# A change to a kernel

A Trainium2 kernel in raw Bass. Each change is traced through the code before it is run; then its result is given, and at the end why.

## The inputs

The reference program's inputs, by name, type and shape:

~~~text
x: float32 [4, 512, 512]
ctx_512: float32 [4, 512, 128]
L0_attn_Wq: float32 [512, 1024]
L0_attn_Wk: float32 [512, 1024]
L0_attn_Wv: float32 [512, 2048]
L0_attn_Wg: float32 [512, 2048]
L0_attn_Ws: float32 [512, 1024]
L0_attn_Wo: float32 [2048, 512]
L0_attn_g_norm_weight: float32 [128]
L0_ffn_gate_w: float32 [1408, 512]
L0_ffn_up_w: float32 [1408, 512]
L0_ffn_down_w: float32 [512, 1408]
L0_ffn_gate_s: float32 [1408]
L0_ffn_up_s: float32 [1408]
L0_ffn_down_s: float32 [512]
~~~

## The kernel

This version passes the check below. Parts that the changes do not touch are left out, as marked.

~~~python
import math
import concourse.bass as bass
from concourse import mybir
from contextlib import ExitStack
F32 = mybir.dt.float32
F32R = mybir.dt.float32r
ALU = mybir.AluOpType
ACT = mybir.ActivationFunctionType
AX = mybir.AxisListType
P = 128
B = 4
T = 512
D = 512
KT = D // P
TT = T // P
NTT = B * TT
# ... lines 17 to 25 left out
S, K, VG, Q = 0, 1, 2, 6
# ... lines 27 to 36 left out
def wait(eng, sem, value):
    if isinstance(value, int) and value <= 0:
        return
    eng.wait_ge(sem, value)
# ... lines 41 to 45 left out
class Norm:
    def __init__(self, ctx, nc, name, acc, slots):
        self.nc, self.acc = nc, acc
        self.stats = ctx.enter_context(nc.sbuf_tensor(name + "_stats", [P, slots, TT, 6], F32))
# ... lines 50 to 62 left out
        self.done = ctx.enter_context(nc.semaphore(name + "_done"))
# ... lines 64 to 67 left out
    def rows(self, b, t):
        return self.acc[:, bass.ds(b * TT + t, 1), :].rearrange("p o d -> p (o d)")
    def statistics(self, b, slot, tiles=range(TT)):
        for t in tiles:
            done = self.nc.vector.bn_stats(self.stats[:, slot, t, :], self.rows(b, t))
            if t == TT - 1:
                done.then_inc(self.stats_ready, 1)
# ... lines 75 to 78 left out
    def inverse_deviation(self, pool, slot, turn):
        nc = self.nc
        pool.wait_ge(self.mv_ready, turn + 1)
        nc.gpsimd.tensor_tensor(self.rstd[:, slot, :], self.mv[:, slot, :, 1], self.eps[:, :], ALU.add)\
            .then_inc(self.var_ready, 1)
        pool.wait_ge(self.var_ready, turn + 1)
        nc.gpsimd.tensor_tensor(self.rstd[:, slot, :], self.rstd[:, slot, :], self.minus_half[:, :], ALU.pow)\
            .then_inc(self.rstd_ready, 1)
    def shifts(self, pool, slot, turn):
        pool.wait_ge(self.rstd_ready, turn + 1)
# ... lines 89 to 97 left out
    def apply(self, engine, b, slot, turn, tiles=range(TT), on=None):
        if 0 in tiles:
            engine.wait_ge(self.rstd_ready, turn + 1)
        for t in tiles:
            a = self.rows(b, t)
            (on or self.nc.vector).tensor_scalar(a, a, self.mv[:, slot, t, 0:1], self.rstd[:, slot, t:t + 1],
                                         ALU.subtract, ALU.mult).then_inc(self.done, 1)
def layer_program(nc, x, ctx_in, Wq, Wk, Wv, Wg, Ws, Wo, gw, gate_w, up_w, down_w, gate_s, up_s, down_s, out,
                  acc, ident, norm):
    with ExitStack() as ctx:
        place = {}
        def sb(name, shape, dt=F32):
            place[name] = (nc.sbuf_base + 31) // 32 * 32
            return ctx.enter_context(nc.sbuf_tensor("a_" + name, shape, dt))
        def over(name, old, shape):
            return nc.alloc_sbuf_tensor_at("x_" + name, shape, F32, offset=place[old])
        def sem(name):
            return ctx.enter_context(nc.semaphore("a_" + name))
        xT_hi = sb("xT_hi", [P, KT, B * T], F32R)
        xT_lo = sb("xT_lo", [P, KT, B * T], F32R)
        raw_qks = sb("raw_qks", [P, KT, 3, P])
        raw_wo = raw_qks[:, :, :, :].rearrange("p k w c -> p (k w c)")[:, 0:2 * D].rearrange("p (k c) -> p k c", k=2)
        raw_vg = sb("raw_vg", [P, KT, 2, 2 * DV])
        vg_raw = raw_vg[:, :, :, :].rearrange("p k w c -> p k (w c)")
        qks_hi = sb("qks_hi", [P, KT, 3, P], F32R)
        qks_lo = sb("qks_lo", [P, KT, 3, P], F32R)
        vg_hi = sb("vg_hi", [P, KT, 4 * DV], F32R)
        vg_lo = sb("vg_lo", [P, KT, 4 * DV], F32R)
        wo_hi = sb("wo_hi", [P, 2, D], F32R)
        wo_lo = sb("wo_lo", [P, 2, D], F32R)
        queries = sb("queries", [P, T])
        keys = sb("keys", [P, T])
        key_rows = sb("key_rows", [P, TT - 1, P])
        keys_turn = sb("keys_turn", [P, 4, TT - 1, 32])
        e_turn = sb("e_turn", [P, 4, TT, 32])
        key_state = sb("key_state", [P, TT - 1, DK])
        eT = sb("eT", [P, 2, T])
        e = sb("e", [P, TT, P])
        rz = sb("rz", [P, T])
        state = sb("state", [P, TT - 1, DV])
        v = sb("v", [P, 2, TT, 2 * DV])
        gate = sb("gate", [P, 2, TT, 2 * DV])
        causal = sb("causal", [P, 2, T])
        og = sb("og", [P, 2 * TT, DV])
        flat = sb("flat", [P, 2 * T])
        okn = flat[:, 0:T]
        wT = okn
        pv = flat[:, T:2 * T].rearrange("p (g m) -> p g m", m=DK)
# ... lines 146 to 151 stand in the diff
        rowsum = sb("rowsum", [P, 2 * TT])
        rs = sb("rs", [P, 2 * TT])
        ss = sb("ss", [P, 2 * TT])
        f1 = sb("f1", [P, 2 * TT])
        f2 = sb("f2", [P, 2 * TT])
        eps = sb("eps", [P, 2 * TT])
        minus_half = sb("minus_half", [P, 2 * TT])
        zero = nc.alloc_sbuf_tensor_at("a_zero", [P, 1, 1], F32, offset=SBUF_LAST)
        ps = ctx.enter_context(nc.psum_tensor("a_ps", [P, 8, 512], F32))
        pj = [ps[:, 0, :], ps[:, 1, :]]
        ch = [ps[:, 2, :], ps[:, 3, :]]
        tb = ps[:, 4, :]
        okb = ps[:, 5, :]
        ob = [ps[:, 6, :], ps[:, 7, :]]
        HALF = [slice(0, DK), slice(DK, P)]
        def x_bank(b, k):
            return ch[k % 2] if b == B - 1 else (ch + ob)[k]
        first_x_in = [sem(f"first_x_in{half}") for half in range(2)]
        x_in = [sem(f"x_in{b}") for b in range(B)]
        gw_in = sem("gw_in")
        gw_ready = sem("gw_ready")
        zeroed = sem("zeroed")
        const_ready = sem("const_ready")
        xt_done = sem("xt_done")
        xhi_ready = sem("xhi_ready")
        xlo_ready = sem("xlo_ready")
        raw_s_in = sem("raw_s_in")
        raw_qk_in = sem("raw_qk_in")
        raw_vg_in = sem("raw_vg_in")
        raw_wo_in = sem("raw_wo_in")
        s_hi_ready = sem("s_hi_ready")
        k_hi_ready = sem("k_hi_ready")
        q_hi_ready = sem("q_hi_ready")
        first_vg_hi = sem("first_vg_hi")
        first_vg_lo = sem("first_vg_lo")
        vg_hi_ready = sem("vg_hi_ready")
        wo_hi_ready = sem("wo_hi_ready")
        s_ready = sem("s_ready")
        k_ready = sem("k_ready")
        q_ready = sem("q_ready")
        vg_ready = sem("vg_ready")
        wo_ready = sem("wo_ready")
        proj_done = sem("proj_done")
        scores_done = sem("scores_done")
        key_states_done = sem("key_states_done")
        keysT_done = sem("keysT_done")
        diag_done = sem("diag_done")
        states_done = sem("states_done")
        oT_done = sem("oT_done")
        wo_done = sem("wo_done")
        okT_done = sem("okT_done")
        ok_done = sem("ok_done")
        pvT_done = sem("pvT_done")
        o_done = sem("o_done")
        e_done = sem("e_done")
        queries_kept = sem("queries_kept")
        keys_kept = sem("keys_kept")
# ... lines 209 to 216 stand in the diff
        oThi_ready = sem("oThi_ready")
        pv_ready = sem("pv_ready")
        sq_done = sem("sq_done")
        e_ready = sem("e_ready")
        clip_done = sem("clip_done")
        gate_ready = sem("gate_ready")
        scan_done = sem("scan_done")
        rz_ready = sem("rz_ready")
        scores_masked = sem("scores_masked")
        key_state_ready = sem("key_state_ready")
        diag_masked = sem("diag_masked")
        state_ready = sem("state_ready")
        oTlo_ready = sem("oTlo_ready")
        added = sem("added")
        okn_ready = sem("okn_ready")
        mx_ready = sem("mx_ready")
        sub_ready = sem("sub_ready")
        sum_ready = sem("sum_ready")
        rs_ready = sem("rs_ready")
        wT_ready = sem("wT_ready")
        og_ready = sem("og_ready")
# ... lines 238 to 244 stand in the diff
        FIRST_ORDER = (S, VG, VG + 1, VG + 2, VG + 3, K, Q)
        def turn_of(m, i):
            return i if m else FIRST_ORDER.index(i)
        def at(n, k):
            return isinstance(n, int) and n == k
        rows_in = [sem(f"rows_in{i}") for i in range(2)]
        keys_in = [sem(f"keys_in{i}") for i in range(2)]
        cleared = sem("cleared")
        values_const = sem("values_const")
        values_ready = sem("values_ready")
        ops_hi = sem("ops_hi")
        ops_ready = sem("ops_ready")
        opsT_done = sem("opsT_done")
        opsT_ready = sem("opsT_ready")
        keys_in_place = sem("keys_in_place")
        max_done = sem("max_done")
        max_read = sem("max_read")
        mhi_ready = sem("mhi_ready")
        mhl_ready = sem("mhl_ready")
        mT_done = sem("mT_done")
        mT_ready = sem("mT_ready")
        mrow_in = sem("mrow_in")
        score_done = [sem(f"score_done{par}") for par in range(2)]
        exp_done = [sem(f"exp_done{par}") for par in range(2)]
        av_done = sem("av_done")
        avs_ready = sem("avs_ready")
        avT_done = sem("avT_done")
        rec_ready = sem("rec_ready")
        avn_ready = sem("avn_ready")
        x_added = sem("x_added")
        words = raw_qks[:, :, :, :].rearrange("p k w c -> p (k w c)")
        kn = words[:, 0:1024].rearrange("p (b t g r) -> p b t g r", b=2, t=TT, g=2)
# ... lines 277 to 320 left out
        def norm_batch(turn):
            return turn % B
        def statistics_of(u):
            for turn, first_unit in NORM_UNIT.items():
                if u in (first_unit, first_unit + 1):
                    half = u - first_unit
                    return turn, (2 * half, 2 * half + 1)
            return None, ()
        def applied_in(u):
            return {first_unit + 1: turn for turn, first_unit in NORM_UNIT.items()}.get(u)
# ... lines 331 to 338 left out
        def f_sem(name):
            return ctx.enter_context(nc.semaphore("f_" + name))
# ... lines 341 to 425 left out
            for c in range(IC - 2):
                for b in range(B):
                    c1, b1 = (c, b + 1) if b < B - 1 else (c + 1, 0)
                    visit(c * B + b, c, b, c1, b1)
            for b in range(B):
                visit(PAIRED + 2 * b, IC - 2, b, LAST, b)
                visit(PAIRED + 2 * b + 1, LAST, b, IC - 2 if b < B - 1 else None, b + 1)
        block = ctx.enter_context(nc.Block())
        def load_s(sp, p):
            sp.dma_start(raw_qks[:, :, 0, :],
                         Ws[:, bass.ts(p, P)].rearrange("(k p) c -> p k c", p=P)).then_inc(raw_s_in, 16)
        def load_vgqk(sp, p):
            for w, m in enumerate((Wv, Wg)):
                sp.dma_start(raw_vg[:, :, w, :],
                             m[:, bass.ts(p, 2 * DV)].rearrange("(k p) c -> p k c", p=P)).then_inc(raw_vg_in, 16)
            for w, m in enumerate((Wq, Wk)):
                sp.dma_start(raw_qks[:, :, 1 + w, :],
                             m[:, bass.ts(p, P)].rearrange("(k p) c -> p k c", p=P)).then_inc(raw_qk_in, 16)
        def load_output(sp, p):
            sp.wait_ge(k_ready, p + 1)
            sp.wait_ge(q_ready, p + 1)
            sp.dma_start(raw_wo, Wo[bass.ts(p, 2 * DV), :].rearrange("(k p) c -> p k c", p=P)).then_inc(raw_wo_in, 16)
        @block.sync
        def _(sp):
            load_s(sp, 0)
            for half in range(2):
                sp.dma_start(acc[:, 2 * half:2 * half + 2, :],
                             x[0, 2 * P * half:2 * P * (half + 1)].rearrange("(t p) d -> p t d", p=P))\
                    .then_inc(first_x_in[half], 16)
            load_vgqk(sp, 0)
            for b in range(1, B):
                sp.dma_start(acc[:, TT * b:TT * (b + 1), :],
# ... lines 458 to 477 stand in the diff
                    row = ROWS * par + MAXROW
                    sp.dma_start(qs[q][row:row + 2, :, :].bitcast(F32),
                                 mT[8 * par:8 * par + 8, q % 2, :]).then_inc(mrow_in, 16)
            def get_rows(u, b, q):
                wait(sp, ops_ready, u - 1)
                wait(sp, values_ready, u - 1)
                if u == 3:
                    sp.wait_ge(norm.done, TT)
                if u >= 3:
                    sp.dma_start(xrows[:, q % 2, :, :], acc[:, bass.ds(b * TT, TT), P * q:P * (q + 1)])\
                        .then_inc(rows_in[q % 2], 16)
                sp.dma_start(krows[:, q % 2, :, :], ctx_rows[:, bass.ds(b * TT, TT), 2 * DH * q:2 * DH * (q + 1)])\
                    .then_inc(keys_in[q % 2], 16)
            def place_keys(u, q):
                sp.wait_ge(opsT_ready, TILES * u + 1)
                for g in range(2):
                    sp.dma_start(ks[q][1][HALF[1 - g], :].bitcast(F32), ks[q][0][HALF[g], :].bitcast(F32))\
                        .then_inc(keys_in_place, 16)
            ctx_rows = ctx_in.rearrange("b (t p) d -> p (b t) d", p=P)
            for n in range(NSTEP - 1):
                p, j = n // B + 1, n % B
                if n == NSTEP - 3:
# ... lines 500 to 509 stand in the diff
                    load_s(sp, p)
                    load_vgqk(sp, p)
                if j == 3 and p < PAIRS:
                    load_output(sp, p)
            get_rows(2, 0, 2)
            place_keys(1, 1)
            get_rows(3, 0, 3)
            put_max_rows(0, 0)
            def load(c):
                for q in range(4):
                    quarter = slice(32 * q, 32 * (q + 1))
                    sp.dma_start(raw_down[quarter, :, :],
                                 down_w[:, P * c + 32 * q:P * c + 32 * (q + 1)].rearrange("(g r) i -> r g i", r=32))\
                        .then_inc(raw_down_in, 16)
                for w, m in enumerate((gate_w, up_w)):
                    for q in range(4):
                        quarter = slice(32 * q, 32 * (q + 1))
                        for k in range(KT):
                            sp.dma_start(raw_gu[quarter, w, P * k:P * (k + 1)].rearrange("r (g h) -> r g h", h=32),
                                         m[bass.ts(c, P), P * k + 32 * q:P * k + 32 * (q + 1)]
                                         .rearrange("(g r) h -> r g h", r=32)).then_inc(raw_gu_in[w], 16)
            def load_first():
                sp.wait_ge(added, TT * NSTEP)
                for q in range(4):
                    sp.dma_start(ds[32 * q:32 * (q + 1), :], down_s.rearrange("(g r) -> r g", r=32),
                                 allow_slow_non_contiguous=True).then_inc(ds_in, 16)
                load(0)
                for scale, m in ((gs_half, gate_s), (us, up_s)):
                    sp.dma_start(scale[:, :], m.rearrange("(c p) -> p c", p=P),
                                 allow_slow_non_contiguous=True).then_inc(scales_in, 16)
            def body(b, first, last):
                if not last:
                    sp.wait_ge(norm.done, TT * (b + 2))
# ... lines 543 to 556 left out
            for b in range(B - 1):
                for half in range(2):
                    sp.wait_ge(norm.done, TT * (2 * B + b) + 2 * half + 2)
                    tiles = slice(TT * b + 2 * half, TT * b + 2 * half + 2)
                    sp.dma_start(out[b, 2 * P * half:2 * P * (half + 1)].rearrange("(t p) d -> p t d", p=P),
                                 acc[:, tiles, :]).then_inc(stored, 16)
# ... lines 563 to 567 left out
        def _(pool):
# ... lines 569 to 586 left out
            def operands(u, b, q):
                wait(pool, opsT_done, TILES * (u - 1))
                pool.wait_ge(keys_in[q % 2], 16 * (2 * b + q // 2 + 1))
                if u < 3:
                    pool.wait_ge(norm.done, TT)
                    rows = acc[:, 0:TT, P * q:P * (q + 1)]
# ... lines 593 to 718 left out
            def body(b, first, last):
                for q in range(4):
# ... lines 721 to 726 left out
                    turn = applied_in(u)
                    if turn is not None:
                        norm.inverse_deviation(pool, NORM_SLOT[turn], turn)
                        norm.apply(pool, norm_batch(turn), NORM_SLOT[turn], turn, on=nc.gpsimd)
# ... lines 731 to 791 left out
        def _(pe):
# ... lines 793 to 800 left out
            def max_scores(u, q, i, par):
# ... lines 802 to 806 left out
                turn = 2 * i + par
                if u == 0:
                    wait(pe, max_read, turn - 1)
                elif q > 0 or turn > 2:
                    pe.wait_ge(max_read, 32 * u + turn - 2)
                elif turn < 2:
                    pe.wait_ge(max_read, 32 * u + turn - 1)
# ... lines 814 to 861 left out
            def transpose_x(b, tiles):
                pe.wait_ge(x_in[b], 16)
                for k in tiles:
# ... lines 865 to 868 left out
                    transpose4(x_bank(b, k), [acc[:, TT * b + t, k * P:(k + 1) * P] for t in range(TT)])\
# ... lines 870 to 889 left out
                else:
                    pe.wait_ge(gate_ready, 4 * m + i - 3)
                if i == S:
                    pe.wait_ge(s_ready, pair + 1)
                if i == K:
                    pe.wait_ge(k_ready, pair + 1)
                if i == Q:
                    pe.wait_ge(q_ready, pair + 1)
                for k in range(KT):
                    if prologue and i == S:
                        pe.wait_ge(xlo_ready, k + 1)
                    if prologue and i == VG:
                        if k == KT - 1:
                            pe.wait_ge(vg_ready, 1)
                        else:
                            pe.wait_ge(first_vg_lo, k + 1)
                    if i in (S, Q, K):
                        w = (S, Q, K).index(i)
                        mm = mm3(pe, bank, (qks_hi[:, k, w, :], qks_lo[:, k, w, :]),
                                 (xT_hi[:, k, b * T:(b + 1) * T], xT_lo[:, k, b * T:(b + 1) * T]), k == 0, k == KT - 1)
                    else:
                        t = b * T + (i - VG) * P
                        mm = mm3(pe, bank, (xT_hi[:, k, t:t + P], xT_lo[:, k, t:t + P]),
                                 (vg_hi[:, k, :], vg_lo[:, k, :]), k == 0, k == KT - 1)
                mm.then_inc(proj_done, 1)
            def key_scores(n):
                pe.wait_ge(keys_kept, n + 1)
                pe.wait_ge(queries_kept, n + 1)
                wait(pe, diag_masked, n)
                for i in range(TT):
                    rows = slice(i * P, (i + 1) * P)
                    for h in range(2):
# ... lines 922 to 933 stand in the diff
                for i in range(TT - 1):
                    for h in range(2):
                        mm = pe.matmul(ch[0][HALF[h], i * DK:(i + 1) * DK], key_rows[:, i, DK * h:DK * (h + 1)],
                                       e[:, i, DK * h:DK * (h + 1)], start=True, stop=True)
                mm.then_inc(key_states_done, 1)
            def diagonals(n):
                for i in range(TT):
                    rows = slice(i * P, (i + 1) * P)
                    for h in range(2):
                        mm = pe.matmul(ch[h][:, rows], eT[HALF[h], n % 2, rows], wT[HALF[h], rows], start=True, stop=True)
                mm.then_inc(diag_done, 1)
            def states(n, j):
                pe.wait_ge(v_ready, 4 * n + 4)
                wait(pe, sub_ready, n)
                for i in range(TT - 1):
                    for h in range(2):
                        mm = pe.matmul(tb[HALF[h], i * P:(i + 1) * P], e[:, i, DK * h:DK * (h + 1)],
                                       v[:, j % 2, i, h * DV:(h + 1) * DV], start=True, stop=True)
                mm.then_inc(states_done, 1)
            def out_rows(n):
                wait(pe, ogs_ready, n)
                for h in range(2):
                    transpose4(ob[h], [og[:, 2 * t + h, :] for t in range(TT)]).then_inc(oT_done, 1)
            def project_out(n, pair, tiles):
                pe.wait_ge(wo_ready, pair + 1)
                wait(pe, oTlo_ready, 2 * n)
                for t in tiles:
                    if t >= 2:
                        wait(pe, added, 4 * (n - 1) + t - 1)
                    for h in range(2):
                        mm = mm3(pe, ob[t % 2], (oT_hi[:, h, t * P:(t + 1) * P], oT_lo[:, h, t * P:(t + 1) * P]),
                                 (wo_hi[:, h, :], wo_lo[:, h, :]), h == 0, h == 1)
                    mm.then_inc(wo_done, 1)
            def slots(n):
# ... lines 968 to 978 left out
                mm.then_inc(okT_done, 1)
# ... lines 980 to 1109 left out
            for half in range(2):
                pe.wait_ge(first_x_in[half], 16)
                for k in range(KT):
                    for t in (2 * half, 2 * half + 1):
                        mm = pe.transpose(x_bank(0, k)[:, t * P:(t + 1) * P], acc[:, t, k * P:(k + 1) * P], ident[:, :])
# ... lines 1115 to 1188 left out
            def f_transpose_x(b, tiles):
                if 0 in tiles:
                    pe.wait_ge(norm.done, TT * 2 * B)
                for k in tiles:
# ... lines 1193 to 1195 left out
                    for t in range(TT):
                        mm = pe.transpose(f_trb[k % 2][:, t * P:(t + 1) * P], acc[:, TT * b + t, k * P:(k + 1) * P],
                                          ident[:, :])
                    mm.then_inc(f_xt_done, 1)
            def first_transposes(g):
                if g == 0:
                    pe.wait_ge(max_read, 32 * UNITS)
                    pe.wait_ge(norm.done, TT * (2 * B - 1))
# ... lines 1204 to 1206 left out
                transpose4(first_bank(g), [acc[:, TT * b + t, k * P:(k + 1) * P] for t in range(TT)])\
                    .then_inc(f_xt_done, 1)
            def body(b, first, last):
                for q in range(4):
                    u = b * 4 + q
                    for s in range(16):
                        turns = [(u + ahead, (q + ahead) % 4, i, par) for ahead, i in max_turns(first, q, s)
                                 if not (last and q + ahead > 3) for par in range(2)]
                        for turn in turns[:1]:
                            max_scores(*turn)
                        scores(u, q, s)
                        for turn in turns[1:]:
                            max_scores(*turn)
# ... lines 1220 to 1244 left out
        def _(act):
            def copy_keys(u, q):
                act.wait_ge(opsT_done, TILES * u + 1)
                nc.scalar.copy(ks[q][0], operand_bank(u, 0)).then_inc(opsT_ready, 1)
            def copy_queries(u, q, i):
                act.wait_ge(opsT_done, TILES * u + i + 1)
                nc.scalar.copy(qs[q][:, i - 1, :], operand_bank(u, i)).then_inc(opsT_ready, 1)
            def copy_max(u, q):
                act.wait_ge(mT_done, u + 1)
                wait(act, mrow_in, 32 * (u - 1))
                nc.scalar.copy(mT[:, q % 2, :], max_rows_bank(u)[0:16, :]).then_inc(mT_ready, 1)
            def copy_weighted(u, g):
                act.wait_ge(av_done, 8 * u + 4 * g + 4)
                wait(act, avT_done, 2 * u + g - 1)
                nc.scalar.copy(avs[:, g, :], avb).then_inc(avs_ready, 1)
            def high_vg():
                act.wait_ge(raw_vg_in, 32)
                for k in range(KT):
                    nc.scalar.copy(vg_hi[:, k, :], vg_raw[:, k, :]).then_inc(vg_hi_ready if k == KT - 1 else first_vg_hi, 1)
            def high_x(b, tiles=range(KT)):
                for k in tiles:
                    act.wait_ge(xt_done, b * KT + k + 1)
                    nc.scalar.copy(xT_hi[:, k, b * T:(b + 1) * T], x_bank(b, k)).then_inc(xhi_ready, 1)
            def keep_keys(src, m):
                wait(act, keys_turned, m - 1)
                nc.scalar.copy(keys[:, :], src).then_inc(keys_kept, 1)
            def keep_queries(src):
                nc.scalar.copy(queries[:, :], src).then_inc(queries_kept, 1)
            def copy_key_rows(m):
                act.wait_ge(keysT_done, m + 1)
                nc.scalar.copy(key_rows[:, :, :].rearrange("p i c -> p (i c)"), okb[:, 0:(TT - 1) * P])\
                    .then_inc(key_rows_ready, 1)
            def copy_proj(m, i, b):
                act.wait_ge(proj_done, PROJ * m + turn_of(m, i) + 1)
                bank = pj[(b + turn_of(m, i)) % 2]
                if i == Q:
                    keep_queries(bank)
                elif i == K:
                    keep_keys(bank, m)
                elif i == S:
                    act.wait_ge(clip_done, m + 1)
                    nc.scalar.activation(eT[:, m % 2, :], eT[:, m % 2, :], ACT.Exp).then_inc(eT_ready, 1)
                else:
                    nc.scalar.copy(v[:, b % 2, i - VG, :], bank[:, 0:2 * DV]).then_inc(v_ready, 1)
                    wait(act, og_ready, 2 * (m - 1))
                    nc.scalar.activation(gate[:, b % 2, i - VG, :], bank[:, 2 * DV:4 * DV], ACT.Tanh,
                                         scale=0.5).then_inc(tanh_ready, 1)
            def copy_oT(n):
                for h in range(2):
# ... lines 1294 to 1299 stand in the diff
            def square_sums(n, half):
                ob = value_banks(n)
                if half:
                    act.wait_ge(og_ready, 2 * n + 1)
                else:
                    act.wait_ge(o_done, n + 1)
                for t in range(TT):
                    g = 2 * t + half
                    sq = nc.scalar.activation(squares[:, g, 0:DV], ob[half][:, t * P:(t + 1) * P], ACT.Square,
                                              scale=DV ** -0.5, accum_out=ss[:, g:g + 1])
                sq.then_inc(sq_done, 1)
            def step(n, p, j, first):
                b1 = (j + 1) % B
                def next_proj(*groups):
                    for i in groups:
                        copy_proj(n + 1, i, b1)
                if not first:
                    square_sums(n - 1, 1)
                into = n == NSTEP - 2
                next_proj(S, K, VG)
                act.wait_ge(sub_ready, n + 1)
                nc.scalar.activation(pv, pv, ACT.Exp, scale=QK_SCALE).then_inc(pv_ready, 1)
                if at(n, 0):
                    high_x(2)
                if at(n, 1):
                    high_x(3, (0, 1))
                next_proj(VG + 1)
                if into:
                    copy_keys(0, 0)
                if not first:
                    copy_oT(n)
# ... lines 1331 to 1342 stand in the diff
            def last_step(n):
                square_sums(n - 1, 1)
                act.wait_ge(sub_ready, n + 1)
                nc.scalar.activation(pv, pv, ACT.Exp, scale=QK_SCALE).then_inc(pv_ready, 1)
                copy_oT(n)
                square_sums(n, 0)
                square_sums(n, 1)
                copy_keys(1, 1)
                for i in range(1, TILES):
                    copy_queries(1, 1, i)
            high_x(0)
            high_vg()
            for i in FIRST_ORDER:
                copy_proj(0, i, 0)
                if i == VG + 1:
                    high_x(1)
            copy_e(0)
            copy_key_rows(0)
            act.wait_ge(gw_ready, 1)
            each_pair(act, step)
            last_step(NSTEP - 1)
            copy_oT(NSTEP)
            copy_max(0, 0)
            def body(b, first, last):
                for q in range(4):
                    u = b * 4 + q
                    more = not (last and q > 1)
                    for s in range(16):
                        if s == 2 and not (first and q == 0):
                            copy_weighted(u - 1, 1)
                        if s == 10:
                            copy_weighted(u, 0)
                        if s % 2 == 0:
# ... lines 1376 to 1390 left out
            def high_weights(c, w):
                if w < 2:
                    act.wait_ge(gu_turn_done, 2 * c + w + 1)
                    nc.scalar.copy(gu_his[:, spare(c), w, :], gu_turned[:, spare(c), w, :]).then_inc(gu_hi_ready, 1)
                else:
                    act.wait_ge(down_turn_done, c + 1)
                    nc.scalar.copy(down_his[:, spare(c), :], down_turned[:, spare(c), :]).then_inc(down_hi_ready, 1)
# ... lines 1398 to 1403 left out
            def high_h(v, b):
                act.wait_ge(h_ready, v + 1)
                wait(act, down_done, 4 * (v - 1))
                nc.scalar.copy(h_hi[:, side(v, b), :], hid[:, side(v, b), :]).then_inc(h_hi_ready, 1)
            def f_high_x(b):
                for k in range(KT):
                    act.wait_ge(f_xt_done, b * KT + k + 1)
                    nc.scalar.copy(xT_hi[:, k, b * T:(b + 1) * T], f_trb[k % 2]).then_inc(f_xhi_ready, 1)
            tanh(0, 0, 0)
            high_h(0, 0)
            def visit(v, c, b, c1, b1):
# ... lines 1415 to 1421 left out
                if paired(v) and c == LAST and b:
                    act.wait_ge(norm.shift_ready, b)
                    for t in range(TT):
                        norm.scaled(b - 1, b - 1, t).then_inc(norm.done, 1)
            each_visit(visit)
        @block.vector
        def _(dve):
# ... lines 1429 to 1443 left out
            def add(u, b, q, g):
                dve.wait_ge(avn_ready, 2 * u + g + 1)
                a = acc[:, bass.ds(b * TT, TT), P * q + 64 * g:P * q + 64 * (g + 1)]
# ... lines 1447 to 1476 left out
            def mask_scores(n):
                dve.wait_ge(scores_done, n + 1)
                for h in range(2):
                    nc.vector.tensor_tensor(causal[:, h, :].rearrange("p (i t) -> p i t", t=P),
                                            ch[h].rearrange("p (i t) -> p i t", t=P),
                                            mask[:, 0:1, :].broadcast_to([P, TT, P]), ALU.mult).then_inc(scores_masked, 1)
            def running_key_states(n):
                dve.wait_ge(key_states_done, n + 1)
                nc.vector.tensor_copy(key_state[:, 0, :], ch[0][:, 0:DK]).then_inc(key_state_ready, 1)
                for i in range(1, TT - 1):
                    dve.wait_ge(key_state_ready, 3 * n + i)
                    nc.vector.tensor_tensor(key_state[:, i, :], key_state[:, i - 1, :], ch[0][:, i * DK:(i + 1) * DK], ALU.add)\
                        .then_inc(key_state_ready, 1)
            def mask_diagonal_blocks(n):
                dve.wait_ge(diag_done, n + 1)
                for h in range(2):
                    masked_h = nc.vector.tensor_tensor(causal[:, h, 0:T].rearrange("p (i t) -> p i t", t=P),
                                                       ch[h].rearrange("p (i t) -> p i t", t=P),
                                                       mask[:, 0:1, :].broadcast_to([P, TT, P]), ALU.mult)
                masked_h.then_inc(diag_masked, 1)
            def running_states(n):
                dve.wait_ge(states_done, n + 1)
                nc.vector.tensor_copy(state[:, 0, :], tb[:, 0:DV]).then_inc(state_ready, 1)
                for i in range(1, TT - 1):
                    dve.wait_ge(state_ready, 3 * n + i)
                    nc.vector.tensor_tensor(state[:, i, :], state[:, i - 1, :], tb[:, i * DV:(i + 1) * DV], ALU.add)\
                        .then_inc(state_ready, 1)
            def low_oT(n):
                for h in range(2):
                    wait(dve, oThi_ready, 2 * (n - 1) + h + 1)
                    nc.vector.scalar_tensor_tensor(out=oT_lo[:, h, :], in0=ob[h],
                                                   scalar=gw_half[:, 0:1], in1=oT_hi[:, h, :].bitcast(F32),
# ... lines 1509 to 1520 stand in the diff
            def add_out(n, b, tiles):
                for t in tiles:
                    wait(dve, wo_done, 4 * (n - 1) + t + 1)
                    a = acc[:, TT * b + t, :]
                    nc.vector.tensor_tensor(a, a, ob[t % 2], ALU.add).then_inc(added, 1)
            def statistics(n, b, tiles=range(TT)):
                dve.wait_ge(added, 4 * n)
                norm.statistics(b, b, tiles)
                if TT - 1 in tiles:
                    dve.wait_ge(norm.stats_ready, b + 1)
                    norm.aggregate(b)
            def normalised_slots(n):
                dve.wait_ge(okT_done, n + 1)
                dve.wait_ge(rz_ready, 2 * n + 2)
                wait(dve, sq_done, 2 * n)
                nc.vector.tensor_tensor(okn, okb, rz[:, :], ALU.mult).then_inc(okn_ready, 1)
            def slot_maxima(n):
                dve.wait_ge(ok_done, n + 1)
                scores = tb.rearrange("p (g m) -> p g m", m=DK)
                nc.vector.tensor_reduce(mx[:, :], scores, AX.X, ALU.max).then_inc(mx_ready, 1)
            def less_maxima(n):
                scores = tb.rearrange("p (g m) -> p g m", m=DK)
                dve.wait_ge(mx_ready, n + 1)
                nc.vector.tensor_tensor(pv, scores,
                                        mx[:, :].rearrange("p (g o) -> p g o", o=1).broadcast_to([P, 2 * TT, DK]),
                                        ALU.subtract).then_inc(sub_ready, 1)
            def slot_sum(n):
                dve.wait_ge(pv_ready, n + 1)
                nc.vector.tensor_reduce(rowsum[:, :], pv, AX.X, ALU.add).then_inc(sum_ready, 1)
            def scaled_weights(n):
                dve.wait_ge(pvT_done, n + 1)
                nc.vector.tensor_tensor(wT, okb, rz[:, :], ALU.mult).then_inc(wT_ready, 1)
            def slot_reciprocals(n):
# ... lines 1554 to 1681 left out
            def add_last(v, b):
# ... lines 1683 to 1696 left out
                for t in range(TT):
                    dve.wait_ge(down_done, 4 * v + t + 1)
                    a = acc[:, TT * b + t, :]
# ... lines 1700 to 1707 left out
            def add_out(v, b):
                for t in range(TT):
                    dve.wait_ge(down_done, 4 * v + t + 1)
                    a = acc[:, TT * b + t, :]
# ... lines 1712 to 1727 left out
            def body(b, first, last):
                for q in range(4):
                    u = b * 4 + q
                    for s in range(16):
                        turn, tiles = statistics_of(u)
                        if turn is not None and s == 6:
                            if turn < B:
                                dve.wait_ge(added, TT * NSTEP)
                            else:
                                dve.wait_ge(x_added, 8 * (turn - B + 1))
                        if turn is not None and s == 10 and TT - 1 in tiles:
                            dve.wait_ge(norm.stats_ready, turn + 1)
# ... lines 1740 to 1750 left out
                        if turn is not None and s in (6, 8):
                            norm.statistics(norm_batch(turn), NORM_SLOT[turn], tiles=[tiles[s // 2 - 3]])
                        if turn is not None and s == 10 and TT - 1 in tiles:
                            norm.aggregate(NORM_SLOT[turn])
# ... lines 1755 to 1794 left out
def decoder_layer(nc, x, ctx_in, Wq, Wk, Wv, Wg, Ws, Wo, gw, gate_w, up_w, down_w, gate_s, up_s, down_s, out):
    with ExitStack() as ctx:
        acc = ctx.enter_context(nc.sbuf_tensor("acc", [P, NTT, D], F32))
        ident = ctx.enter_context(nc.sbuf_tensor("ident", [P, P], F32))
        norm = Norm(ctx, nc, "norm", acc, B)
        layer_program(nc, x, ctx_in, Wq, Wk, Wv, Wg, Ws, Wo, gw, gate_w, up_w, down_w, gate_s, up_s, down_s, out,
                      acc, ident, norm)
# ... lines 1802 to 1805 left out
def kernel(**inputs):
# ... lines 1807 to 1812 left out
    for name in _INS:
        a = _np.ascontiguousarray(inputs[name])
        arrays[f"in_{name}_dram"] = a
        args.append(nc.dram_tensor(f"in_{name}_dram", a.shape, _mybir.dt.from_np(a.dtype), kind="ExternalInput").ap())
    for i, (shape, dtype) in enumerate(_OUTS):
        dt = _mybir.dt.from_np(_np.dtype(dtype))
        args.append(nc.dram_tensor(f"out_{i}_dram", shape, dt, kind="ExternalOutput").ap())
# ... lines 1820 to 1822 left out
~~~

## The check

Each version is built for the chip and then run in the instruction-level simulator with its race detector on. The run must end, and the outputs must be finite and agree with the reference within bounds. A version can fail by a data race, a semaphore race, a deadlock, NaN or inf, wrong values, a read of memory that it has not written, or a refusal by the build. The simulator fills memory that was never written with NaN and refuses most reads of bytes that still belong to an earlier tile.

## Change 1, to the kernel above

~~~diff
--- before.py
+++ after.py
@@ -146,6 +146,8 @@
         squares = flat.rearrange("p (g c) -> p g c", c=DV).bitcast(mybir.dt.bfloat16)
         oT_hi = sb("oT_hi", [P, 2, T], F32R)
         oT_lo = sb("oT_lo", [P, 2, T], F32R)
+        key_blocks = nc.dram_tensor("a_key_blocks", [4, 32, 4, (TT - 1) * 32], F32)
+        e_blocks = nc.dram_tensor("a_e_blocks", [4, 32, 4, TT * 32], F32)
         mask = sb("mask", [P, 1, P])
         gw_half = sb("gw_half", [P, 1])
         mx = sb("mx", [P, 2 * TT])
@@ -209,8 +211,10 @@
         key_rows_ready = sem("key_rows_ready")
         e_turned = sem("e_turned")
         keys_turned = sem("keys_turned")
-        e_moved = sem("e_moved")
-        key_rows_moved = sem("key_rows_moved")
+        e_out = sem("e_out")
+        keys_out = sem("keys_out")
+        e_back = sem("e_back")
+        keys_back = sem("keys_back")
         eT_ready = sem("eT_ready")
         v_ready = sem("v_ready")
         tanh_ready = sem("tanh_ready")
@@ -238,7 +242,6 @@
         fac = sem("fac")
         ogs_ready = sem("ogs_ready")
         FAC = 5
-        MOVES = 16 * 16
         def each_pair(eng, step):
             for n in range(NSTEP - 1):
                 step(n, n // B, n % B, n == 0)
@@ -458,20 +461,27 @@
                              x[b].rearrange("(t p) d -> p t d", p=P)).then_inc(x_in[b], 16)
             sp.dma_start(gw_half[:, :], gw.rearrange("(p o) -> p o", o=1)).then_inc(gw_in, 16)
             load_output(sp, 0)
-            def move_keys(m):
+            def put_blocks(dram, turn, done):
+                for r in range(4):
+                    sp.dma_start(dram[:, :, r, :].rearrange("s j x -> j s x"),
+                                 turn[32 * r:32 * (r + 1), :, :, :].rearrange("j s i x -> j s (i x)")).then_inc(done, 16)
+            def get_blocks(dram, turn, done):
+                sp.dma_start(turn[:, :, :, :].rearrange("p s i x -> p (s i x)"),
+                             dram[:, :, :, :].rearrange("s j r x -> (s j) (r x)")).then_inc(done, 16)
+            def put_e(m):
+                sp.wait_ge(e_turned, m)
+                wait(sp, e_back, 16 * (m - 1))
+                put_blocks(e_blocks, e_turn, e_out)
+            def put_keys(m):
                 sp.wait_ge(keys_turned, m)
-                sp.wait_ge(key_states_done, m)
-                for r in range(4):
-                    for c in range(4):
-                        sp.dma_start(key_rows[32 * c:32 * (c + 1), :, 32 * r:32 * (r + 1)],
-                                     keys_turn[32 * r:32 * (r + 1), c, :, :]).then_inc(key_rows_moved, 16)
-            def move_e(m):
-                sp.wait_ge(e_turned, m)
-                sp.wait_ge(okT_done, m)
-                for r in range(4):
-                    for c in range(4):
-                        sp.dma_start(e[32 * c:32 * (c + 1), :, 32 * r:32 * (r + 1)],
-                                     e_turn[32 * r:32 * (r + 1), c, :, :]).then_inc(e_moved, 16)
+                wait(sp, keys_back, 16 * (m - 1))
+                put_blocks(key_blocks, keys_turn, keys_out)
+            def get_e(m):
+                sp.wait_ge(e_out, 64 * m)
+                get_blocks(e_blocks, e_turn, e_back)
+            def get_keys(m):
+                sp.wait_ge(keys_out, 64 * m)
+                get_blocks(key_blocks, keys_turn, keys_back)
             def put_max_rows(u, q):
                 sp.wait_ge(mT_ready, u + 1)
                 for par in range(2):
@@ -500,10 +510,12 @@
                     sp.wait_ge(wo_ready, PAIRS)
                     for q in range(2):
                         get_rows(q, 0, q)
-                move_keys(n + 1)
+                put_e(n + 1)
+                put_keys(n + 1)
+                get_e(n + 1)
+                get_keys(n + 1)
                 if n == NSTEP - 2:
                     place_keys(0, 0)
-                move_e(n + 1)
                 if j == 0 and p < PAIRS:
                     sp.wait_ge(wo_ready, p)
                     sp.wait_ge(vg_ready, p)
@@ -922,12 +934,8 @@
                         mm = pe.matmul(ch[h][:, rows], keys[HALF[h], rows], queries[HALF[h], rows], start=True, stop=True)
                 mm.then_inc(scores_done, 1)
             def rows_in_place(n):
-                if n:
-                    pe.wait_ge(key_rows_moved, MOVES * n)
-                    pe.wait_ge(e_moved, MOVES * n)
-                else:
-                    pe.wait_ge(key_rows_ready, 1)
-                    pe.wait_ge(e_ready, 1)
+                pe.wait_ge(key_rows_ready, n + 1)
+                pe.wait_ge(e_ready, n + 1)
             def key_states(n):
                 rows_in_place(n)
                 pe.wait_ge(scores_masked, 2 * n + 1)
@@ -1294,6 +1302,16 @@
                     wait(act, oT_done, 2 * (n - 1) + h + 1)
                     nc.scalar.activation(oT_hi[:, h, :], ob[h], ACT.Copy,
                                          scale=gw_half[:, 0:1]).then_inc(oThi_ready, 1)
+            def rows_of_e(m):
+                act.wait_ge(e_back, 16 * m)
+                act.wait_ge(okT_done, m)
+                nc.scalar.copy(e[:, :, :].rearrange("p i (b r) -> p b i r", b=4),
+                               e_turn[:, :, :, :]).then_inc(e_ready, 1)
+            def rows_of_keys(m):
+                act.wait_ge(keys_back, 16 * m)
+                act.wait_ge(key_states_done, m)
+                nc.scalar.copy(key_rows[:, :, :].rearrange("p i (b r) -> p b i r", b=4),
+                               keys_turn[:, :, :, :]).then_inc(key_rows_ready, 1)
             def copy_e(m):
                 act.wait_ge(e_done, m + 1)
                 nc.scalar.copy(e[:, :, :].rearrange("p i c -> p (i c)"), tb).then_inc(e_ready, 1)
@@ -1331,12 +1349,14 @@
                 if into:
                     copy_queries(0, 0, 1)
                     copy_queries(0, 0, 2)
+                rows_of_e(n + 1)
                 next_proj(VG + 2)
                 if at(n, 1):
                     high_x(3, (2, 3))
                 if into:
                     copy_queries(0, 0, 3)
                     copy_queries(0, 0, 4)
+                rows_of_keys(n + 1)
                 next_proj(VG + 3)
                 next_proj(Q)
                 square_sums(n, 0)
@@ -1509,12 +1529,12 @@
                                                    op0=ALU.mult, op1=ALU.subtract).then_inc(oTlo_ready, 1)
             def turn_e(m):
                 dve.wait_ge(eT_ready, m + 1)
-                wait(dve, e_moved, MOVES * (m - 1))
+                dve.wait_ge(e_ready, m)
                 nc.vector.transpose(e_turn[:, :, :, :],
                                     eT[:, m % 2, :].rearrange("p (i s r) -> p s i r", i=TT, s=4)).then_inc(e_turned, 1)
             def turn_keys(m):
                 dve.wait_ge(keys_kept, m + 1)
-                wait(dve, key_rows_moved, MOVES * (m - 1))
+                dve.wait_ge(key_rows_ready, m)
                 nc.vector.transpose(keys_turn[:, :, :, :],
                                     keys[:, 0:(TT - 1) * P].rearrange("p (i s r) -> p s i r", i=TT - 1, s=4))\
                     .then_inc(keys_turned, 1)
~~~

### Trace

1. Hunks in order.
- Hunk 1: DRAM scratch `key_blocks` [4,32,4,96] and `e_blocks` [4,32,4,128].
- Hunk 2: `e_moved`/`key_rows_moved` go; `e_out`, `keys_out`, `e_back`, `keys_back` arrive.
- Hunk 3: `MOVES` goes.
- Hunk 4 (SP): 16 SBUF-to-SBUF DMAs per matrix become 4 puts to DRAM and 1 get back into the same `e_turn`/`keys_turn`.
- Hunk 5: SP loop order becomes put_e, put_keys, get_e, get_keys, then `place_keys(0, 0)`.
- Hunk 6 (PE): `rows_in_place` waits `key_rows_ready` and `e_ready` at n+1.
- Hunk 7 (ACT): new `rows_of_e` and `rows_of_keys` copies into `e` and `key_rows`.
- Hunk 8: they are placed before VG+2 and before VG+3.
- Hunk 9 (DVE): `turn_e`, `turn_keys` wait `e_ready`, `key_rows_ready` at m.

2. Is the new permutation the old one? The old code gave `e[32c+j, i, 32r+x] = e_turn[32r+j, c, i, x]`. The put writes `dram[s, j, r, (i x)] = e_turn[32r+j, s, i, x]`, shapes [32,4,128] on both sides. The get views DRAM as `(s j) (r x)`: s has stride 32*512, j has stride 512, so both merge into 128 rows of 512. It leaves `turn[32s+j, r, i, x]`. The copy sets `e[p, i, 32b+x] = turn[p, b, i, x]`, so `e[32s+j, i, 32b+x] = e_turn_old[32b+j, s, i, x]`. Sample: s=2, j=5, b=1 gives e partition 69, column 32+x, from old partition 37, block 2; the old rule gives the same. For keys, i runs over 3 and rows are 4*96 = 384 elements; the map is identical.

3. Are the operands legal? Each put reads 32 partitions with dim 0 stepping one row; later dims stay in the partition. The get covers 128 partitions. The ACT copies have three free dims (4, 4 or 3, 32), SBUF to SBUF, fp32 on both sides. The DMAs neither cast nor touch PSUM. Every DRAM element is named once: r = 0..3, all s, j, x. `nc.dram_tensor` is called without `kind`; the Trainium skill does not say what the default is, and the only printed calls pass a kind. That remains a small build question.

4. Could the get overwrite `e_turn` while puts still read it? Four puts add 64, and `sp.wait_ge(e_out, 64 * m)` stands before the get. For m=1 that is 64, for m=15 it is 960. Puts for m+1 are issued only after this wait in SP program order, so no later put can fill the count. The skill's DMA page says only the full increment means landed, and warns about two DMAs sharing a semaphore; here the wait is for the full total of everything issued, which closes it. The same wait makes the DRAM data landed before it is read.

5. Could put m overwrite DRAM that get m-1 is reading? `wait(sp, e_back, 16 * (m - 1))`: m=2 waits 16, m=15 waits 224. One get adds 16, so the total is exact. Keys match. ACT waits `e_back` at 16m; get m+1 needs `e_turned` m+1, which needs `e_ready` m+1, which follows that ACT copy. No other increment can meet the wait.

6. Do the ready counts agree? `copy_e(0)` and `copy_key_rows(0)` make 1. `rows_of_e(n + 1)` runs for n=0..30 if NSTEP is 32 (lines for NSTEP are left out, but both loops use NSTEP-1). After m=1 the count is 2; after m=15 it is 16. PE for n=0 waits 1, for n=7 waits 8, for n=15 waits 16. All increments are on ACT, a strict FIFO engine, so no two engines race to raise a count.

7. May `turn_e(m)` overwrite `e_turn` early? It waits `e_ready` m, which is `rows_of_e(m-1)`: m=1 needs only `copy_e(0)`, m=2 needs `rows_of_e(1)`, which itself waited for the get. Thus put, get and copy all precede the transpose. `turn_keys` is the same with `key_rows_ready`. Neither wait adds a cycle: `eT_ready` m+1 and `keys_kept` m+1, waited just before, come from ACT step m-1, after step m-2's row copies in ACT order.

8. May ACT overwrite `e` or `key_rows` while PE reads the older version? `rows_of_e(m)` waits `okT_done` m, the very guard the removed `move_e` held, and ACT has additionally passed `sub_ready` n+1 in this step. `less_maxima(n)` follows `slot_maxima(n)` and its `ok_done`, while `normalised_slots(n)` waits `okT_done` n+1. States use `tb`, as the slot scores read by `less_maxima` do. Whether `states(n)` is issued before okT is in left-out lines, but the ordering demanded is no weaker than before. `rows_of_keys` waits `key_states_done` m, emitted by the last reader `key_states(m-1)`. Closed.

9. Can ACT block for ever? At `rows_of_e(n+1)` ACT needs `e_back`, hence on SP: `e_turned` n+1, then `keys_turned` n+1 (put_keys stands before get_e). These need S and K of n+1, already copied by `next_proj(S, K, VG)`. So does DVE reach both turns without anything ACT makes later? Later ACT products are VG+2, VG+3, Q, `square_sums(n, 0)`, and in step 1 `high_x(3, (2, 3))`. If DVE waited on one of those before `turn_keys(n+1)`, a cycle would form. `mask_scores(n)`, the running states and `normalised_slots(n)` depend on step n-1 products; `slot_sum(n)` on `pv_ready`, already issued; `low_oT(n)` on `copy_oT(n)`, already issued before `rows_of_e`. The order in DVE's step is in lines left out, so the cycle is neither shown nor fully excluded.

10. Does SP hold the blocks behind another wait? At j=3 `load_output` waits `k_ready`, `q_ready` p+1 after get_keys of that iteration, and those weights serve the projection of n+1 in the same step. With n=3 this is pair 1, used by PE for step 4. At n=NSTEP-3 `wo_ready` PAIRS precedes the puts, as it preceded `move_keys`. That pair is first projected in step 13, and its predecessor's last projection belongs to step 12. The makers of `wo_ready` are left out; ACT's printed step makes none of it. At n=NSTEP-2 `place_keys(0, 0)` now follows the gets and needs `opsT_ready` 1, made by `copy_keys(0, 0)` before `rows_of_e`. `copy_queries` stand on either side and do not need `keys_in_place` on ACT.

11. Does PE hold back ACT? `key_states(n+1)` waits `e_ready` n+2, but `key_scores(n+1)` needs `queries_kept` n+2, which ACT makes at the end of step n, after both row copies. PE order therefore does not need a copy that ACT has still to reach.

12. Are later overlays on `e_turn` or `keys_turn` exposed? The final uses are now ACT reads for m=31. Formerly, after the last turn, the completion of moves was learned through PE's `rows_in_place`; PE now waits `e_ready` 32 and `key_rows_ready` 32, which cover put, get and copy. Any chain through that PE wait still orders them. Semaphores grow by two.

13. Weighing: the layout, DMA totals, buffer reuse and counts all close. The riskiest new access is the get writing back into `e_turn`, closed by `sp.wait_ge(e_out, 64 * m)` before it and `dve.wait_ge(e_ready, m)` after it. The leftover risks are a cycle through the unseen DVE order (step 9) and the default DRAM kind. Nothing printed leads to a failure, so a pass is forecast.

Verdict before the run: it passes the check (chance of passing: 83 in 100).

### Result

The version passed the check. It also gave the right result on a Trainium2 chip.

## Why change 1 passed

A near version failed with a data race:

~~~text
RaceCondition: Single-core race (core 0)
WRITE(a_e_turn) without proper synchronization with prior op WRITE(a_e_turn) that updates a_test_in to 32, but this WRITE only waited on a_test_in >= 0. The prior op is SDMA packets on HWDGE queue of SP (qSPDynamicHW) engines 0,1,2,3,4,5,6,7,8,9,10,11,12,13,14,15 (#13 on engine 0).
Prior Instruction I-95 :  SP DMACopy wait:S[a_test_in]>=16 out=[dt.float32@a_e_turn_set:[[512, 128], [1, 512]]] in=[dt.float32@a_test_set:[[512, 128], [1, 512]]] queue=qSPDynamicHW mode=Copy oob_is_err=True cce_op=AluOpType.bypass single_packet=False ant_dge_precooked=True  update:S[a_test_in]+=16
[cut]
~~~

From that version to this one (the hunks that bear on the fault; 6 others are left out):

~~~diff
--- before.py
+++ after.py
@@ -461,23 +462,25 @@
             sp.dma_start(gw_half[:, :], gw.rearrange("(p o) -> p o", o=1)).then_inc(gw_in, 16)
             load_output(sp, 0)
-            sp.wait_ge(x_in[1], 16)
-            sp.dma_start(test_dram[:, :], acc[:, 4, :]).then_inc(test_in, 16)
-            sp.wait_ge(test_in, 16)
-            sp.dma_start(e_turn[:, :, :, :].rearrange("p a b c -> p (a b c)"), test_dram[:, :]).then_inc(test_in, 16)
-            sp.wait_ge(test_in, 32)
-            def move_keys(m):
+            def put_blocks(dram, turn, done):
+                for r in range(4):
+                    sp.dma_start(dram[:, :, r, :].rearrange("s j x -> j s x"),
+                                 turn[32 * r:32 * (r + 1), :, :, :].rearrange("j s i x -> j s (i x)")).then_inc(done, 16)
+            def get_blocks(dram, turn, done):
+                sp.dma_start(turn[:, :, :, :].rearrange("p s i x -> p (s i x)"),
+                             dram[:, :, :, :].rearrange("s j r x -> (s j) (r x)")).then_inc(done, 16)
+            def put_e(m):
+                sp.wait_ge(e_turned, m)
+                wait(sp, e_back, 16 * (m - 1))
+                put_blocks(e_blocks, e_turn, e_out)
+            def put_keys(m):
                 sp.wait_ge(keys_turned, m)
-                sp.wait_ge(key_states_done, m)
-                for r in range(4):
-                    for c in range(4):
-                        sp.dma_start(key_rows[32 * c:32 * (c + 1), :, 32 * r:32 * (r + 1)],
-                                     keys_turn[32 * r:32 * (r + 1), c, :, :]).then_inc(key_rows_moved, 16)
-            def move_e(m):
-                sp.wait_ge(e_turned, m)
-                sp.wait_ge(okT_done, m)
-                for r in range(4):
-                    for c in range(4):
-                        sp.dma_start(e[32 * c:32 * (c + 1), :, 32 * r:32 * (r + 1)],
-                                     e_turn[32 * r:32 * (r + 1), c, :, :]).then_inc(e_moved, 16)
+                wait(sp, keys_back, 16 * (m - 1))
+                put_blocks(key_blocks, keys_turn, keys_out)
+            def get_e(m):
+                sp.wait_ge(e_out, 64 * m)
+                get_blocks(e_blocks, e_turn, e_back)
+            def get_keys(m):
+                sp.wait_ge(keys_out, 64 * m)
+                get_blocks(key_blocks, keys_turn, keys_back)
             def put_max_rows(u, q):
                 sp.wait_ge(mT_ready, u + 1)
@@ -1302,4 +1303,14 @@
                     nc.scalar.activation(oT_hi[:, h, :], ob[h], ACT.Copy,
                                          scale=gw_half[:, 0:1]).then_inc(oThi_ready, 1)
+            def rows_of_e(m):
+                act.wait_ge(e_back, 16 * m)
+                act.wait_ge(okT_done, m)
+                nc.scalar.copy(e[:, :, :].rearrange("p i (b r) -> p b i r", b=4),
+                               e_turn[:, :, :, :]).then_inc(e_ready, 1)
+            def rows_of_keys(m):
+                act.wait_ge(keys_back, 16 * m)
+                act.wait_ge(key_states_done, m)
+                nc.scalar.copy(key_rows[:, :, :].rearrange("p i (b r) -> p b i r", b=4),
+                               keys_turn[:, :, :, :]).then_inc(key_rows_ready, 1)
             def copy_e(m):
                 act.wait_ge(e_done, m + 1)
@@ -1339,4 +1350,5 @@
                     copy_queries(0, 0, 1)
                     copy_queries(0, 0, 2)
+                rows_of_e(n + 1)
                 next_proj(VG + 2)
                 if at(n, 1):
@@ -1517,10 +1530,10 @@
             def turn_e(m):
                 dve.wait_ge(eT_ready, m + 1)
-                wait(dve, e_moved, MOVES * (m - 1))
+                dve.wait_ge(e_ready, m)
                 nc.vector.transpose(e_turn[:, :, :, :],
                                     eT[:, m % 2, :].rearrange("p (i s r) -> p s i r", i=TT, s=4)).then_inc(e_turned, 1)
             def turn_keys(m):
                 dve.wait_ge(keys_kept, m + 1)
-                wait(dve, key_rows_moved, MOVES * (m - 1))
+                dve.wait_ge(key_rows_ready, m)
                 nc.vector.transpose(keys_turn[:, :, :, :],
                                     keys[:, 0:(TT - 1) * P].rearrange("p (i s r) -> p s i r", i=TT - 1, s=4))\
~~~

The riskiest new access is `get_blocks`, an SP DMA that writes `a_e_turn`, a buffer that DVE also writes with `nc.vector.transpose`. SP's own waits do not by themselves order DVE. DVE must learn that the DMA has landed.

The chain is printed. `rows_of_e(m)` waits `act.wait_ge(e_back, 16 * m)`, copies `e_turn` and raises `e_ready` to m + 1. `turn_e(m + 1)` then waits `dve.wait_ge(e_ready, m)`, evaluated at m + 1. `rows_of_keys` and `key_rows_ready` do the same for `keys_turn`.

The near version wrote `e_turn` from `test_dram`, raising `test_in` to 32. Only SP waited for 32. This version drops that DMA, and its own DMA into `e_turn` is followed by the chain above. The message names that DMA as the prior write, and a later write that waited on `a_test_in >= 0`. The later write is not named. It is likely the first transpose, `turn_e(1)`: its `wait(dve, e_moved, MOVES * (m - 1))` has value 0 and is skipped by `wait`, while `eT_ready` comes from ACT, which nothing printed ties to `test_in`.

The deciding rule comes from the message and the skill's DMA page: a DMA's write is ordered before another access through a wait on its full completion count that reaches the other engine.

The trace in hindsight. The forecast was right. Steps 5 and 7 decided it, with step 4 for the puts.

Step 9, false: "`normalised_slots(n)` depend on step n-1 products". It waits `sq_done` 2n, which `square_sums(n - 1, 1)` completes at the start of ACT step n; that still precedes `rows_of_e`. Its list of later ACT products is also short: at n = NSTEP - 2 `copy_queries(0, 0, 3)` and `copy_queries(0, 0, 4)` follow `rows_of_e`, and `rows_of_keys(n + 1)` follows it in every step.

Step 10, false: "That pair is first projected in step 13", predecessor's last in "step 12". With NSTEP 32, the last pair's first projection is m = 28, made in step 27; the predecessor's last, m = 27, in step 26.

Step 9's cycle, the default DRAM kind in step 3 and the issue order in step 8 rested on left-out lines or an unknown; the simulator and chip runs settle that none fails.

To carry over. When a DMA newly writes back into a buffer that another engine also writes, follow its completion semaphore to that engine's next write, and, where the DMA can come before that engine's first trip, check that the first trip is not a wait on 0 that the helper drops.
